# A change to a kernel

A Trainium2 kernel in raw Bass. Each change is traced through the code before it is run; then its result is given, and at the end why.

## The inputs

From the reference program:

~~~python
kernel_name = 'mk_prb_d1_jaxref_r4_88d2cc'
~~~

The reference program's inputs, by name, type and shape:

~~~text
L0_attn_x: float32 [16, 512, 256]
L0_attn_Wq: float32 [256, 256]
L0_attn_Wk: float32 [256, 256]
L0_attn_Wv: float32 [256, 256]
L0_attn_Wo: float32 [256, 256]
L0_attn_qn_w: float32 [16]
L0_attn_kn_w: float32 [16]
L0_ffn_centroids: float32 [8, 256]
L0_ffn_ln_g: float32 [256]
L0_ffn_ln_b: float32 [256]
L0_ffn_w1: float32 [8, 256, 1024]
L0_ffn_b1: float32 [8, 1024]
L0_ffn_w2: float32 [8, 1024, 256]
L0_ffn_b2: float32 [8, 256]
~~~

## The kernel

This version passes the check below. Parts that the changes do not touch are left out, as marked.

~~~python
import numpy as np
import concourse.bass as bass
from concourse import mybir
from contextlib import ExitStack
F32 = mybir.dt.float32
F32R = mybir.dt.float32r
BF16 = mybir.dt.bfloat16
I32 = mybir.dt.int32
U32 = mybir.dt.uint32
ALU = mybir.AluOpType
ACT = mybir.ActivationFunctionType
AX = mybir.AxisListType
B, N, D = 16, 512, 256
H, DH = 16, 16
E, F = 8, 1024
T = B * N
C = T // E
P = 128
NT = T // P
CH = N // P
KD = D // P
# ... lines 22 to 27 left out
BITS = 3
CAND = 2 ** BITS - 1
LOW_BITS = 14
HIGH_STEPS = (32 - LOW_BITS) // BITS
LOW_STEPS = -(-LOW_BITS // BITS)
STEPS = HIGH_STEPS + LOW_STEPS
# ... lines 34 to 37 left out
PRODUCTS = ((0, 0), (0, 1), (1, 0))
HS = 32
PERIODS = 8
# ... lines 41 to 50 left out
def build(nc, a, out):
    with ExitStack() as ctx:
        k = {}
        for name, shape, dt in (("ident", [P, P], F32), ("gain", [P, KD], F32), ("offset", [P, KD], F32),
                                ("order_rows", [P, NT], I32), ("eps_ln", [P, CH], F32), ("half", [P, 2 * CH], F32)):
# ... lines 56 to 77 left out
            block.vector(vector_program)
            block.gpsimd(gpsimd_program)
def scored(at):
    if at == 2 * (B - SCORE_FROM):
        return B - 1
    return SCORE_FROM + at // 2 if at in range(0, 2 * (B - 1 - SCORE_FROM), 2) else None
# ... lines 84 to 95 stand in the diff
    return squares_at(nb, u) + 2
def ordered(at):
    return {ORDER: (0, 1), ORDER + 1: (2, 3, 4), ORDER + 2: (5, 6, 7)}.get(at, ())
def attention_and_routing(nc, a, out, k, ctx):
    x_batch = a["x"].rearrange("b (c p) d -> b p c d", p=P)
    out_batch = out.rearrange("(b c p) d -> b p c d", c=CH, p=P)
# ... lines 102 to 105 left out
    def sb2(name, shape, dt, later):
        with nc.sbuf_tensor(name, shape, dt) as first:
            pass
        return first, sb(f"{name}_{later[0]}", shape, later[1])
    def ps(name, shape):
        return ctx.enter_context(nc.psum_tensor(name, shape, F32))
    def sem(name):
        return ctx.enter_context(nc.semaphore(name))
    ctx.enter_context(nc.allow_low_precision(reason="integers of at most P are exact in bfloat16"))
    w_act = {n: [sb2(f"w{n}{i}", [P, KD, D], F32R, ("act", F32)) for i in range(2)] for n in "qk"}
    w = {n: [sb(f"w{n}{i}", [P, KD, D], F32R) for i in range(2)] for n in "vo"}
    for n in "qk":
        w[n] = [first for first, _ in w_act[n]]
# ... lines 119 to 123 left out
    cent = sb("cent", [P, KD, E])
    centg = sb("centg", [P, KD, 32])
    oc = sb("oc", [P, E])
    xb = [sb(f"xb{i}", [P, CH, D]) for i in range(XB)]
# ... lines 128 to 138 left out
    xh = [sb(f"xh{i}", [P, KD, N], F32R) for i in range(2)]
    xl = [sb(f"xl{i}", [P, KD, N], F32R) for i in range(2)]
# ... lines 141 to 149 left out
    stack = {n: [sb(f"st{n}{u}", [P, 4, N], F32R) for u in range(2)] for n in "qk"}
# ... lines 151 to 155 left out
    oT = [first for first, _ in oT_hid]
    rden = [sb(f"rden{i}", [P, 16]) for i in range(2)]
    otok = sb("otok", [P, 16, 32])
    onf = sb("onf", [P, N])
    onh = sb("onh", [P, 2, N], F32R)
    onl = sb("onl", [P, 2, N], F32R)
    ao = [sb(f"ao{i}", [P, 2, D]) for i in range(2)]
# ... lines 163 to 167 left out
    ones_h = sb("ones_h", [P, P], BF16)
    below = sb("below", [P, P], BF16)
# ... lines 170 to 173 left out
    part_cnt = sb("part_cnt", [P, CAND], BF16)
    gem = sb("gem", [P, CAND])
    gt = sb("gt", [P, NT], BF16)
    gt_cnt = sb("gt_cnt", [P, 1], BF16)
    eq = sb("eq", [P, NT], BF16)
# ... lines 179 to 183 left out
    sel = sb("sel", [P, NT], BF16)
    taken = sb("taken", [P, NT])
    sel_last = sb("sel_last", [P, NT], BF16)
# ... lines 187 to 192 left out
    iota = sb("iota", [P, P])
    iota_h = sb("iota_h", [P, NT], BF16)
    S = [ps(f"S{i}", [P, 2, N]) for i in range(2)]
    pv = ps("pv", [P, N])
    W = [ps(f"W{i}", [P, N]) for i in range(2)]
    R = ps("R", [P, N])
    c_w = {n: sem(f"c_load_{n}") for n in "qkvo"}
    c_const, c_hi, c_lo, c_wq, c_flag, c_gain, c_offb, c_oc, c_ocs, c_dve, c_pool, c_below, c_pv = (
        sem(f"c_{n}") for n in ("const", "hi", "lo", "wq", "flag", "gain", "offb", "oc", "ocs", "dve", "pool", "below", "pv"))
    c_xh = [sem(f"c_xh{m}") for m in range(2)]
    c_x0, c_ssq, c_lg, c_rs = (sem(f"c_{n}") for n in ("x0", "ssq", "lg", "rs"))
    s_x = [sem(f"s_x{i}") for i in range(XB)]
    s_bn, s_mv, s_ve, s_rstd, s_v2, s_rstd2, s_xn, s_turn, s_xT, s_sc, s_sT, s_sm, s_score, s_xh, s_xl = (
        sem(f"s_{n}") for n in ("bn", "mv", "ve", "rstd", "v2", "rstd2", "xn", "turn", "xT", "sc", "sT", "sm", "score", "xh", "xl"))
    s_proj, s_raw, s_sq, s_ssq, s_lg, s_rs, s_rk, s_rsq, s_rq, s_full, s_hi, s_lo = (
# ... lines 208 to 221 stand in the diff
                     for i in range(HOT)] for j in range(2))
    hot_p, hot_t = ([h.rearrange("p (t q s) -> p t q s", t=COLS // 2, s=2) for h in hs] for hs in (hot_p, hot_t))
    hot_e = [xb[0][:, i, :].bitcast(BF16).rearrange("p (t q s) -> p t q s", t=COLS // 2, s=2) for i in range(2)]
    iota_r = xb[0][:, 2, 0:P].bitcast(BF16).rearrange("p (q s) -> p q s", s=2)
    word = xb[0][:, 0:2, :].rearrange("p c d -> p (c d)").bitcast(I32)
    part = xb[1][:, 0:2, :].rearrange("p c d -> p (c d)").bitcast(I32)
    low = xb[2][:, 0:2, :].rearrange("p c d -> p (c d)").rearrange("p (e t) -> p e t", e=E)
    high_key, low_key = R[:, 5 * NT:6 * NT], R[:, 6 * NT:7 * NT]
# ... lines 230 to 234 left out
    def load_first_x(e, half):
        at = slice(2 * half, 2 * half + 2)
        e.dma_start(xb[0][:, at, :], x_batch[0][:, at, :]).then_inc((s_x[0], c_x0)[half], 16)
    def put_part(e, nb, u, n, part):
        i = "qk".index(n)
# ... lines 240 to 249 left out
    def stack_rows(e, u, n, part, r):
        src = parts_dram[u, "qk".index(n), part].rearrange("(p e d) n -> e d p n", e=2, d=DH)
# ... lines 252 to 254 left out
    def get_stack(e, nb, u):
        if nb:
            e.wait_ge(s_qk, HS * (nb - 1) + 16 * u + 16)
        half = 16 * (2 * nb + u + 1)
        e.wait_ge(s_part["k", "hi"], half)
        stack_rows(e, u, "k", 0, 0)
        stack_rows(e, u, "k", 0, 2)
        e.wait_ge(s_part["k", "lo"], half)
        stack_rows(e, u, "k", 1, 1)
        e.wait_ge(s_part["q", "hi"], half)
        stack_rows(e, u, "q", 0, 0)
        stack_rows(e, u, "q", 0, 1)
        e.wait_ge(s_part["q", "lo"], half)
# ... lines 268 to 294 left out
    def sync_program(e, x):
# ... lines 296 to 301 left out
        e.dma_start(land["o"], a["wo"]).then_inc(c_w["o"], 16)
# ... lines 303 to 321 left out
    def turn_x(e, m, d):
# ... lines 323 to 325 left out
        elif m >= 2:
            e.wait_ge(s_sT, m)
        to = S[m][:, d, :] if m < 2 else R[:, :]
        for c in range(CH):
            ins = e.transpose(to[:, c * P:(c + 1) * P], xb[m % XB][:, c, d * P:(d + 1) * P], k["ident"][:, :])
        ins.then_inc(s_turn, 1)
    def score_x(e, m):
# ... lines 333 to 335 left out
        elif m == 1:
            e.wait_ge(s_sT, 1)
        for d in range(KD):
            for j in range(4):
                ins = e.matmul(R[32 * j:32 * j + 32, 0:P], centg[:, d, :],
# ... lines 341 to 343 left out
    def project_qk(e, nb, i):
        u, n = i // 2, "qk"[i % 2]
        e.wait_ge(s_xl, 1 if nb == 0 else 2 * nb + 2)
        if i >= 2:
            e.wait_ge(s_raw, 4 * nb + turn_of(nb, i) - 1)
        elif nb >= 3:
            e.wait_ge(s_ao, 2 * (nb - 3) + i + 1)
        elif nb:
            e.wait_ge(s_v, 2 * (nb - 1) + i + 1)
        for j in range(6):
            d, (pw, px) = j // 3, PRODUCTS[j % 3]
            if nb == 0 and j == 3:
                e.wait_ge(s_xl, 2)
# ... lines 357 to 362 stand in the diff
        for c in range(2):
            at = (2 * i + c) * P
            for j in range(6):
                d, (px, pw) = j // 3, PRODUCTS[j % 3]
                ins = e.matmul(W[i][:, c * D:(c + 1) * D], (xh, xl)[px][nb % 2][:, d, at:at + P], w["v"][pw][:, d, :],
                               start=(j == 0), stop=(j == 5))
        ins.then_inc(s_vp, 1)
    def project_o(e, b, i):
        e.wait_ge(s_onl, 2 * b + 2)
        if b + 2 < B:
            e.wait_ge(s_v, 2 * (b + 2) + i + 1)
        else:
            e.wait_ge(s_ao, 2 * (b - 1) + i + 1)
        for c in range(2):
            at = (2 * i + c) * P
            for j in range(6):
                u, (px, pw) = j // 3, PRODUCTS[j % 3]
                ins = e.matmul(W[i][:, c * D:(c + 1) * D], (onh, onl)[px][:, u, at:at + P], w["o"][pw][:, u, :],
                               start=(j == 0), stop=(j == 5))
        ins.then_inc(s_wo, 1)
    def heads(e, b, hs):
        n = HS * b + hs
        u, g, c, i = hs // 16, hs // 8 % 2, hs // 2 % 4, hs % 2
        p = 2 * g + i
        if hs % 16 == 0:
            e.wait_ge(s_stack[u], 192 * (b + 1))
        if n >= 2:
            e.wait_ge(s_exp, n - 1)
        for h in range(2):
            ins = e.matmul(S[n % 2][:, h, :], stack["k"][u][64 * h:64 * h + 64, p, c * P:(c + 1) * P],
                           stack["q"][u][64 * h:64 * h + 64, p, :], start=True, stop=True)
        ins.then_inc(s_qk, 1)
    def weigh(e, t):
        b, u, g, c = t // 16, t // 8 % 2, t // 4 % 2, t % 4
        e.wait_ge(s_exp, 2 * t + 2)
        if t % 16 == 0:
            e.wait_ge(s_v, 2 * b + 2)
        if c == 0 and t:
            e.wait_ge(s_oT, t // 4)
        if t == 0:
            e.wait_ge(c_ocs, 1)
        for j in range(4):
            ins = e.matmul(pv[32 * j:32 * j + VW, :], v[b % 2][:, c, 8 * u + 4 * g + j, :],
                           prob[(2 * t + j // 2) % RING][:, j % 2, :], start=(c == 0), stop=(c == 3))
        ins.then_inc(s_pv, 1)
    def shift_tensor(e, n, u):
# ... lines 409 to 411 left out
                e.wait_ge(g_red, 16 * n + i - 1)
            for h in range(2):
                ins = e.matmul(S[i % 2][:, h, :], stack["q"][u][64 * h:64 * h + 48, p, c * P:(c + 1) * P],
                               stack["k"][u][64 * h:64 * h + 48, p, :], start=True, stop=True)
            ins.then_inc(g_mm, 1)
        e.wait_ge(g_neg, n + 1)
# ... lines 418 to 442 stand in the diff
            ins = e.matmul(R[:, 0:2 * NT], hot_p[i % HOT][:, t // 2, :, t % 2], hot_t[i % HOT][:, t // 2, :, t % 2],
                           start=(i == 0 and t == 0), stop=(i == PERIODS - 1 and t == COLS - 1))
        ins.then_inc(r_order, 1)
    def tensor_program(e, x):
        e.wait_ge(c_const, 16 * CONSTS)
        turn_x(e, 0, 0)
        turn_x(e, 0, 1)
        for i in (1, 0, 3, 2):
            e.wait_ge(c_hi, 2 - i % 2)
            e.wait_ge(c_lo, 2 - i % 2)
            project_qk(e, 0, i)
# ... lines 454 to 457 left out
        project_v(e, 0, 0)
        project_v(e, 0, 1)
# ... lines 460 to 462 left out
        for d in range(KD):
            ins = e.matmul(pv[:, 0:E], offb[:, d, :], cent[:, d, :], start=(d == 0), stop=(d == KD - 1))
        ins.then_inc(c_oc, 1)
        project_qk(e, 1, 0)
        project_qk(e, 1, 1)
# ... lines 468 to 475 left out
        for b in range(B):
            nb = b + 1
            for kk in range(PERIODS):
                at = PERIODS * b + kk
                if kk % 4 == 0:
                    with e.If(needed > 0):
                        u = kk // 4
                        e.wait_ge(s_stack[u], 192 * (b + 1))
                        if b or u:
                            e.wait_ge(s_exp, 4 * at)
                        shift_tensor(e, 2 * b + u, u)
                lean = at >= PERIODS * (B - 1) - 2
                heads(e, b, 4 * kk)
                if not lean:
                    heads(e, b, 4 * kk + 1)
                if at:
                    weigh(e, 2 * at - 2)
                if lean:
                    heads(e, b, 4 * kk + 1)
                    heads(e, b, 4 * kk + 2)
                if at:
                    weigh(e, 2 * at - 1)
                if scored(at - 3) is not None:
                    score_x(e, scored(at - 3))
                for i in ordered(at - 1):
                    order_tensor(e, i)
                if at == PERIODS * B - 2:
                    x["turn"](e, 0, 0)
# ... lines 504 to 526 stand in the diff
        for fc in range(1, NFC):
            x["layer_up"](e, 0, fc)
            if fc == 3:
                x["turn"](e, 1, 0)
                x["turn"](e, 1, 1)
        e.wait_ge(x["f_nf"], 2)
        project_o(e, B - 1, 0)
        project_o(e, B - 1, 1)
    def evict_xT(e, m, d):
        e.wait_ge(s_turn, 2 * m + d + 1)
        if m >= XRING:
            e.wait_ge(s_xl, 2 * (m - XRING) + 2)
        e.activation(xT[m % XRING][:, d, :], R[:, :], ACT.Copy).then_inc(s_xT, 1)
    def round_first(e, m):
        for d in range(KD):
            e.wait_ge(s_turn, 2 * m + d + 1)
            e.activation(xh[m][:, d, :], S[m][:, d, :], ACT.Copy).then_inc(c_xh[m], 1)
    def keep_first(e, m):
        for d in range(KD):
            e.wait_ge(s_xl, 2 * m + d + 1)
            e.activation(xT[m][:, d, :], S[m][:, d, :], ACT.Copy).then_inc(s_xT, 1)
    def first_square(e, n):
        e.wait_ge(s_raw, 2 - n)
        e.activation(sq[:, n, :], raw[0][:, n, :], ACT.Square).then_inc(s_sq, 1)
    def first_inverse_rms(e, n):
        at = slice(32 * n, 32 * n + 32)
# ... lines 553 to 570 left out
    def evict_o(e, b, i):
        e.wait_ge(s_wo, 2 * b + i + 1)
        if b:
            e.wait_ge(s_out[i], 16 * b)
        e.activation(ao[i][:, :, :].rearrange("p c d -> p (c d)"), W[i][:, :], ACT.Copy).then_inc(s_ao, 1)
    def put_out(e, b, i):
        e.wait_ge(s_ao, 2 * b + i + 1)
        e.dma_start(out_batch[b][:, 2 * i:2 * i + 2, :], ao[i][:, :, :]).then_inc(s_out[i], 16)
    def softmax(e, n):
        e.wait_ge(s_qk, n + 1)
        if n >= RING:
            e.wait_ge(s_pv, (n - RING) // 2 + 1)
        e.activation(prob[n % RING][:, :, :], S[n % 2][:, :, :], ACT.Exp).then_inc(s_exp, 1)
    def scalar_program(e, x):
# ... lines 585 to 608 left out
        for b in range(B):
            nb = b + 1
            for kk in range(PERIODS):
                at = PERIODS * b + kk
                if scored(at - 2) is not None:
                    evict_xT(e, scored(at - 2), 0)
                if scored(at - 3) is not None:
# ... lines 616 to 632 stand in the diff
            put_out(e, B - 1, i)
    def moments(e, m):
        e.wait_ge(s_x[m % XB], 16 * (m // XB + 1))
        if m >= 2:
            e.wait_ge(s_mv, m - 1)
        for c in range(CH):
# ... lines 639 to 665 left out
    def split_first(e, m):
        for d in range(KD):
            e.wait_ge(c_xh[m], d + 1)
            e.tensor_tensor(xl[m][:, d, :], S[m][:, d, :], xh[m][:, d, :].bitcast(F32), ALU.subtract).then_inc(s_xl, 1)
# ... lines 670 to 679 left out
    def keep_score(e, m):
# ... lines 681 to 683 left out
        e.transpose(sT[:, :, :].rearrange("p c e -> p (c e)"), R[:, 0:P]).then_inc(s_sT, 1)
# ... lines 685 to 691 left out
        e.tensor_tensor(scores[:, :, CH * m:CH * (m + 1)].rearrange("p e c -> p c e"), sm[:, :, :],
                        oc[:, :].unsqueeze(1).broadcast_to([P, CH, E]), ALU.add).then_inc(s_score, 1)
    def turn_raw(e, nb, i):
        u, n = i // 2, i % 2
        e.wait_ge(s_proj, 4 * nb + turn_of(nb, i) + 1)
        if nb:
            e.wait_ge(s_full, 2 * (2 * (nb - 1) + u) + 2)
        e.transpose(raw[u][:, n, :], W[n][:, :]).then_inc(s_raw, 1)
# ... lines 700 to 715 left out
    def copy_v(e, nb, i):
        e.wait_ge(s_vp, 2 * nb + i + 1)
        if nb >= 2:
            e.wait_ge(s_pv, 16 * (nb - 1))
        e.tensor_copy(v[nb % 2][:, 2 * i:2 * i + 2, :, 0:DH],
                      W[i][:, :].rearrange("p (c h d) -> p c h d", c=2, h=H)).then_inc(s_v, 1)
    def denominators(e, b, q):
        n = 4 * b + q
        e.wait_ge(s_pv, 4 * n + 4)
        if n >= 2:
            e.wait_ge(s_otok, n - 1)
        e.transpose(oT[n % 2][:, :, :].rearrange("p r w -> p (r w)"), pv[:, :]).then_inc(s_oT, 1)
        e.wait_ge(s_oT, n + 1)
        e.reciprocal(rden[n % 2][:, :], oT[n % 2][:, :, DH]).then_inc(s_rden, 1)
    def turn_o(e, b, u):
        n = 2 * b + u
        e.wait_ge(s_otok, 2 * n + 2)
        if n:
            e.wait_ge(s_onl, n)
        e.transpose(onf[:, :], otok[:, :, :].rearrange("p r w -> p (r w)")).then_inc(s_on, 1)
# ... lines 736 to 748 left out
    def split_scores(e):
        words = scores[:, :, :].rearrange("p e t -> p (e t)")
        e.wait_ge(s_score, B)
        e.tensor_scalar(word, words.bitcast(I32), 31, 1, ALU.arith_shift_right, ALU.logical_shift_right).then_inc(r_split, 1)
        e.wait_ge(r_split, 1)
        e.tensor_tensor(word, word, words.bitcast(I32), ALU.bitwise_xor).then_inc(r_split, 1)
        e.wait_ge(r_split, 2)
        e.tensor_scalar(part, word, LOW_BITS, None, ALU.arith_shift_right).then_inc(r_split, 1)
        e.wait_ge(r_split, 3)
        e.tensor_scalar(words, part, UNIT, None, ALU.mult).then_inc(r_split, 1)
        e.tensor_scalar(word, word, 2 ** LOW_BITS - 1, None, ALU.bitwise_and).then_inc(r_split, 1)
        e.wait_ge(r_split, 5)
        e.tensor_copy(low[:, :, :].rearrange("p e t -> p (e t)"), word).then_inc(r_split, 1)
    def ask(e, ex, i):
        n = STEPS * ex + i
        if i == 0:
            if ex == 0:
                e.wait_ge(r_split, 6)
            else:
                e.wait_ge(r_sel, 2 * ex)
            e.scalar_tensor_tensor(high_key, taken[:, :], TAKEN, scores[:, ex, :], ALU.mult, ALU.add).then_inc(r_key, 1)
            e.memset(best[:, :], START).then_inc(r_key, 1)
            e.wait_ge(r_key, 4 * ex + 2)
        elif i == HIGH_STEPS:
            e.wait_ge(r_best, n)
            e.scalar_tensor_tensor(low_key, high_key, best[:, 0:1], low[:, ex, :], ALU.subtract, ALU.add).then_inc(r_key, 1)
            e.wait_ge(r_key, 4 * ex + 3)
            e.memset(best[:, :], 0.0).then_inc(r_key, 1)
            e.wait_ge(r_key, 4 * ex + 4)
        else:
            e.wait_ge(r_best, n)
        key = high_key if i < HIGH_STEPS else low_key
        e.scalar_tensor_tensor(ge[:, :, :], key.unsqueeze(1).broadcast_to([P, CAND, NT]), best[:, 0:1],
                               cand[:, i, :].unsqueeze(2).broadcast_to([P, CAND, NT]), ALU.subtract, ALU.is_ge).then_inc(r_ge, 1)
        e.wait_ge(r_ge, n + 1)
        e.tensor_reduce(part_cnt[:, :], ge[:, :, :], AX.X, ALU.add).then_inc(r_pc, 1)
    def answer(e, ex, i):
        n = STEPS * ex + i
        e.wait_ge(r_cnt, n + 1)
        e.tensor_scalar(gem[:, :], R[:, 0:CAND], float(C), None, ALU.is_ge, ALU.add, accum_out=digit[:, :]).then_inc(r_dg, 1)
        e.wait_ge(r_dg, n + 1)
        e.scalar_tensor_tensor(best[:, :], digit[:, :], STEP[i], best[:, :], ALU.mult, ALU.add).then_inc(r_best, 1)
    def choose(e, ex):
        n = 3 * ex
        e.wait_ge(r_best, STEPS * (ex + 1))
        e.tensor_scalar(gt[:, :], low_key, best[:, 0:1], None, ALU.is_gt).then_inc(r_ch, 1)
        e.tensor_scalar(eq[:, :], low_key, best[:, 0:1], None, ALU.is_equal).then_inc(r_ch, 1)
        e.wait_ge(r_ch, n + 1)
        e.tensor_reduce(gt_cnt[:, :], gt[:, :], AX.X, ALU.add).then_inc(r_ch, 1)
    def choose_ties(e, ex):
        e.wait_ge(r_tie, ex + 1)
        e.tensor_scalar(need[:, :], R[:, 0:1], -1.0, float(C), ALU.mult, ALU.add).then_inc(r_place, 1)
        e.tensor_tensor_scan(csum[:, 1:1 + NT], R[:, 2 * NT:3 * NT], zero[:, :], 0.0, ALU.add, ALU.add).then_inc(r_place, 1)
        e.wait_ge(r_place, 8 * ex + 2)
        e.tensor_tensor(rank[:, :], R[:, NT:2 * NT], csum[:, 0:NT], ALU.add).then_inc(r_place, 1)
        e.wait_ge(r_place, 8 * ex + 3)
        e.scalar_tensor_tensor(tie[:, :], rank[:, :], need[:, 0:1], eq[:, :], ALU.is_lt, ALU.mult).then_inc(r_place, 1)
        e.wait_ge(r_place, 8 * ex + 4)
        e.tensor_tensor(sel[:, :], gt[:, :], tie[:, :], ALU.add).then_inc(r_sel, 1)
        e.wait_ge(r_sel, 2 * ex + 1)
        e.tensor_tensor(taken[:, :], taken[:, :], sel[:, :], ALU.add).then_inc(r_sel, 1)
    def place(e, ex):
        n = 8 * ex + 4
        if ex + 1 < E - 1:
            e.wait_ge(r_cnt, STEPS * (ex + 1) + 1)
        else:
            e.wait_ge(r_rank, E)
        e.tensor_tensor_scan(csum[:, 1:1 + NT], R[:, 2 * NT:3 * NT], zero[:, :], 0.0, ALU.add, ALU.add).then_inc(r_place, 1)
        e.wait_ge(r_place, n + 1)
        e.tensor_tensor(rank[:, :], R[:, NT:2 * NT], csum[:, 0:NT], ALU.add).then_inc(r_place, 1)
        e.wait_ge(r_place, n + 2)
        e.scalar_tensor_tensor(rank[:, :], rank[:, :], float(C * ex), sel[:, :], ALU.add, ALU.mult).then_inc(r_place, 1)
        e.wait_ge(r_place, n + 3)
        e.tensor_tensor(slot[:, :], slot[:, :], rank[:, :], ALU.add).then_inc(r_place, 1)
    def rest(e):
        e.wait_ge(r_sel, 2 * (E - 1))
        e.tensor_scalar(sel_last[:, :], taken[:, :], -1.0, 1.0, ALU.mult, ALU.add).then_inc(r_last, 1)
    def place_rest(e):
        e.wait_ge(r_rank, E)
        e.wait_ge(r_place, 8 * (E - 1))
        e.tensor_tensor_scan(csum[:, 1:1 + NT], R[:, 4 * NT:5 * NT], zero[:, :], 0.0, ALU.add, ALU.add).then_inc(r_last, 1)
        e.wait_ge(r_last, 2)
        e.tensor_tensor(rank_last[:, :], R[:, 3 * NT:4 * NT], csum[:, 0:NT], ALU.add).then_inc(r_last, 1)
        e.wait_ge(r_last, 3)
        e.scalar_tensor_tensor(rank_last[:, :], rank_last[:, :], float(C * (E - 1)), sel_last[:, :], ALU.add, ALU.mult).then_inc(r_last, 1)
        e.wait_ge(r_last, 4)
        e.tensor_tensor(slot_i[:, :], slot[:, :], rank_last[:, :], ALU.add).then_inc(r_last, 1)
        e.wait_ge(r_last, 5)
        e.tensor_scalar(slot_div[:, :], slot_i[:, :], P.bit_length() - 1, None, ALU.logical_shift_right).then_inc(r_last, 1)
        e.tensor_scalar(slot_i[:, :], slot_i[:, :], P - 1, None, ALU.bitwise_and).then_inc(r_last, 1)
        e.wait_ge(r_last, 6)
        e.tensor_copy(slot_t[:, :], slot_div[:, :]).then_inc(r_last, 1)
        e.wait_ge(r_last, 7)
        e.tensor_copy(slot_p[:, :], slot_i[:, :]).then_inc(r_last, 1)
    def order_columns(e, i):
        def pair(t, n):
            return t[:, COLS * i:COLS * (i + 1)].rearrange("p (t s) -> p t s", s=2).unsqueeze(2).broadcast_to([P, COLS // 2, n, 2])
        def rows(n):
            return iota_r[:, 0:n, :].unsqueeze(1).broadcast_to([P, COLS // 2, n, 2])
        if i == 0:
            e.wait_ge(r_last, 9)
            e.wait_ge(r_iota, 2)
        if i >= HOT:
            e.wait_ge(r_order, i - HOT + 1)
        if i >= 2:
            e.wait_ge(r_hot, i - 1)
        e.tensor_tensor(hot_e[i % 2], rows(NT), pair(slot_t, NT), ALU.is_equal).then_inc(r_eq, 1)
        e.tensor_tensor(hot_p[i % HOT], rows(P), pair(slot_p, P), ALU.is_equal)
        e.wait_ge(r_eq, i + 1)
        e.tensor_scalar(hot_t[i % HOT][:, :, 0:NT, :], hot_e[i % 2], tokens[:, 0:1], None, ALU.mult)
        e.tensor_tensor(hot_t[i % HOT][:, :, NT:2 * NT, :], hot_e[i % 2], pair(iota_h, NT), ALU.mult).then_inc(r_hot, 1)
    def keep_order(e):
        e.wait_ge(r_order, PERIODS)
        e.tensor_copy(slot[:, :], R[:, 0:NT]).then_inc(r_last, 1)
        e.wait_ge(r_last, 10)
        e.scalar_tensor_tensor(k["order_rows"][:, :], R[:, NT:2 * NT], float(P), slot[:, :], ALU.mult, ALU.add).then_inc(r_kept, 1)
    def vector_program(e, x):
# ... lines 866 to 868 left out
        e.memset(pv[:, :], 0.0).then_inc(c_pv, 1)
# ... lines 870 to 888 left out
        turn_raw(e, 0, 1)
# ... lines 890 to 892 left out
        turn_raw(e, 0, 0)
# ... lines 894 to 896 left out
        turn_raw(e, 0, 3)
        first_rest(e, 1)
        turn_raw(e, 0, 2)
        turn_back(e, 0, 0, "q")
        first_rest(e, 0)
        copy_v(e, 0, 0)
        split_first(e, 1)
        copy_v(e, 0, 1)
        e.wait_ge(c_oc, 1)
        e.tensor_copy(oc[:, :], pv[:, 0:E]).then_inc(c_ocs, 1)
# ... lines 907 to 910 left out
        turn_raw(e, 1, 0)
# ... lines 912 to 915 left out
        turn_back(e, 0, 1, "k")
        turn_back(e, 0, 1, "q")
        for b in range(B):
            nb = b + 1
            for kk in range(PERIODS):
                at = PERIODS * b + kk
# ... lines 922 to 927 stand in the diff
                if ex is not None and i == 0 and ex:
                    choose_ties(e, ex - 1)
                if ex is not None and i == 1 and ex:
                    place(e, ex - 1)
                if ex is not None and ex < E - 1:
                    if i:
                        answer(e, ex, i - 1)
                    if i < STEPS:
                        ask(e, ex, i)
                    else:
                        choose(e, ex)
                if ex == E - 1 and i == 0:
# ... lines 940 to 949 stand in the diff
                    norm_x(e, scored(at - 1))
                    second_variance(e, scored(at - 1))
                if scored(at - 3) is not None:
                    keep_score(e, scored(at - 3))
# ... lines 954 to 962 stand in the diff
                    turn_o(e, b, 0)
                if b and kk == 0:
                    denominators(e, b - 1, 3)
                if kk in (2, 4, 6):
                    denominators(e, b, kk // 2 - 1)
# ... lines 968 to 971 left out
                if at == ORDER - PERIODS:
                    e.tensor_copy(iota_h[:, :], iota[:, 0:NT]).then_inc(r_iota, 1)
                    e.tensor_copy(iota_r, iota[:, :].unsqueeze(2).broadcast_to([P, P, 2])).then_inc(r_iota, 1)
# ... lines 975 to 995 left out
    def first_power(e, m):
# ... lines 997 to 999 left out
        e.tensor_tensor(rstd[m % 2][:, :], veps[m % 2][:, :], k["half"][:, 0:CH], ALU.pow).then_inc(s_rstd, 1)
    def second_power(e, m):
# ... lines 1002 to 1004 left out
        e.tensor_tensor(rstd2[m % 2][:, :], var2[m % 2][:, :], k["half"][:, 0:CH], ALU.pow).then_inc(s_rstd2, 1)
    def split_x(e, nb):
        src, i = xT[nb % XRING], nb % 2
        e.wait_ge(s_xT, 2 * nb + 2)
        if nb >= 2:
            e.wait_ge(s_vp, 2 * (nb - 1))
        e.tensor_copy(xh[i][:, :, :], src[:, :, :]).then_inc(s_xh, 1)
        e.wait_ge(s_xh, nb - 1)
        for d in range(KD):
            e.tensor_tensor(xl[i][:, d, :], src[:, d, :], xh[i][:, d, :].bitcast(F32), ALU.subtract).then_inc(s_xl, 1)
    def square(e, nb, i):
        u, n = i // 2, i % 2
        e.wait_ge(s_raw, 4 * nb + turn_of(nb, i) + 1)
        if 2 * nb + u:
            e.wait_ge(s_ssq, 2 * nb + u)
        e.tensor_tensor(sq[:, n, :], raw[u][:, n, :], raw[u][:, n, :], ALU.mult).then_inc(s_sq, 1)
    def scale_qk(e, nb, u):
        n = 2 * nb + u
        q, kk = (raw[u][:, i, :].rearrange("p (r d) -> p r d", d=DH) for i in range(2))
# ... lines 1024 to 1029 left out
        q, kk = (raw[0][:, i, :].rearrange("p (r d) -> p r d", d=DH) for i in range(2))
# ... lines 1031 to 1038 left out
    def split_qk(e, nb, u):
        half = 2 * nb + u
        for i, n in ((1, "k"), (0, "q")):
            done = 2 * half + 2 - i
            e.wait_ge(s_full, done)
            if half:
                e.wait_ge(s_part[n, "hi"], 16 * half)
            e.tensor_copy(hi[:, i, :], full[:, i, :]).then_inc(s_hi, 1)
            e.wait_ge(s_hi, done)
            if half:
                e.wait_ge(s_part[n, "lo"], 16 * half)
            e.tensor_tensor(lo[:, i, :], full[:, i, :], hi[:, i, :].bitcast(F32), ALU.subtract).then_inc(s_lo, 1)
    def divide(e, b, q):
        n, g = 4 * b + q, q % 2
        e.wait_ge(s_rden, n + 1)
        if n >= 2:
            e.wait_ge(s_on, n // 2)
        e.tensor_tensor(otok[:, :, DH * g:DH * (g + 1)], oT[n % 2][:, :, 0:DH],
                        rden[n % 2][:, :].unsqueeze(2).broadcast_to([P, 16, DH]), ALU.mult).then_inc(s_otok, 1)
    def split_o(e, b, u):
        n = 2 * b + u
        e.wait_ge(s_on, n + 1)
        if b:
            e.wait_ge(s_wo, 2 * b)
        e.tensor_copy(onh[:, u, :], onf[:, :]).then_inc(s_onh, 1)
        e.wait_ge(s_onh, n + 1)
        e.tensor_tensor(onl[:, u, :], onf[:, :], onh[:, u, :].bitcast(F32), ALU.subtract).then_inc(s_onl, 1)
    def gpsimd_program(e, x):
        e.memset(k["eps_ln"][:, :], LN_EPS)
        e.memset(k["half"][:, :], -0.5).then_inc(c_below, 1)
# ... lines 1069 to 1075 left out
        e.memset(below[:, :], 1.0).then_inc(c_below, 1)
        e.wait_ge(c_below, 2)
        e.affine_select(out=below[:, :], in_=below[:, :], compare_op=ALU.is_ge, fill=0.0,
# ... lines 1079 to 1082 left out
        square(e, 0, 3)
        square(e, 0, 2)
        second_power(e, 1)
        scale_qk(e, 0, 1)
        square(e, 1, 0)
        split_qk(e, 0, 1)
        for b in range(B):
            nb = b + 1
            for kk in range(PERIODS):
                at = PERIODS * b + kk
                if scored(at) is not None:
# ... lines 1094 to 1103 stand in the diff
                for u in range(2):
                    if nb < B and squares_at(nb, u) + 1 == at:
                        scale_qk(e, nb, u)
                if nb < B and (back_at(nb, 0) + 1 == at):
                    split_qk(e, nb, 0)
                if nb == B and kk == 2:
# ... lines 1110 to 1129 left out
    tiles = dict(xT=xT, xb=xb, xh=xh, xl=xl, stack=stack, prob=prob, sq=sq, full=full, hi=hi, lo=lo,
                 act=[later for n in "qk" for _, later in w_act[n]], w1=[later for _, later in xT_w1],
                 nT=[later for _, later in raw_nT], v_hid=v1_hid, prob_hid=[later for _, later in prob_hid],
                 oT_hid=[later for _, later in oT_hid],
                 scores=scores, onh=onh, onl=onl, flat=flat, S=S, pv=pv, W=W, R=R,
                 s_xl=s_xl, s_sc=s_sc, s_vp=s_vp, s_ssq=s_ssq, s_lo=s_lo, s_part=s_part, s_exp=s_exp, s_oT=s_oT, s_wo=s_wo,
                 s_pv=s_pv, s_ao=s_ao, s_out=s_out, s_raw=s_raw, s_full=s_full, s_rsq=s_rsq, r_key=r_key, r_order=r_order,
                 r_kept=r_kept)
    return tiles, dict(sync=sync_program, tensor=tensor_program, scalar=scalar_program, vector=vector_program,
                       gpsimd=gpsimd_program)
def experts(nc, a, out, k, ctx, t):
# ... lines 1141 to 1147 left out
    def sem(name):
        return ctx.enter_context(nc.semaphore(name))
# ... lines 1150 to 1156 left out
    order = k["order_rows"]
# ... lines 1158 to 1183 left out
    f_const, f_one = sem("f_const"), sem("f_one")
    f_w1, f_w2, f_w1h, f_w1l, f_w2h, f_w2l = (sem(f"f_{n}") for n in ("w1", "w2", "w1h", "w1l", "w2h", "w2l"))
    f_b2 = [sem(f"f_b2{i}") for i in range(2)]
    f_g = [sem(f"f_g{u}") for u in range(G)]
    f_bn, f_mv, f_std, f_zs, f_zv, f_turn, f_nf, f_nh, f_nl, f_base = (
        sem(f"f_{n}") for n in ("bn", "mv", "std", "zs", "zv", "turn", "nf", "nh", "nl", "base"))
    f_up, f_act, f_hh, f_hv, f_hl, f_dn, f_y = (sem(f"f_{n}") for n in ("up", "act", "hh", "hv", "hl", "dn", "y"))
    f_out = [sem(f"f_out{u}") for u in range(2)]
    def load_w1(e, ex):
        if ex:
            e.wait_ge(f_w1l, SPLITS * ex)
        else:
            e.wait_ge(t["s_xl"], 2 * B)
# ... lines 1197 to 1199 left out
    def load_w2(e, ex):
        if ex:
            e.wait_ge(f_w2l, SPLITS * ex)
        else:
            e.wait_ge(t["r_order"], PERIODS)
        for i in range(2):
            e.dma_start(w2raw[i].rearrange("p (c d) -> p c d", d=D), a["w2"][ex][:, 4 * i:4 * i + 4, :]).then_inc(f_w2, 16)
    def load_b2(e, ex):
        if ex == 0:
            e.wait_ge(t["r_key"], 4 * (E - 1))
        if ex >= 2:
            e.wait_ge(f_base, 4 * (2 * (ex - 2) + 1) + 4)
        e.dma_start(b2[ex % 2], a["b2"][ex:ex + 1].broadcast_to([P, D])).then_inc(f_b2[ex % 2], 16)
# ... lines 1213 to 1215 left out
    def sync_program(e):
        load_w2(e, 0)
        for ex in range(E):
# ... lines 1219 to 1222 left out
        for u in range(2):
            e.wait_ge(t["s_out"][u], 16 * B)
            e.wait_ge(f_out[u], 16 * CH * E)
    def turn(e, n, d):
# ... lines 1227 to 1231 left out
        if n == 0:
            if d == 0:
                e.wait_ge(t["r_kept"], 1)
            else:
                e.wait_ge(t["s_ao"], 2 * B - 3)
        if n == 1 and d:
            e.wait_ge(t["s_oT"], 4 * B)
# ... lines 1239 to 1241 left out
    def layer_up(e, n, fc):
# ... lines 1243 to 1248 left out
        elif j % 2 == 0:
            e.wait_ge(t["s_exp"], HS * B - 1 + j // 2)
# ... lines 1251 to 1255 left out
    def layer_down(e, n, c, fc):
        if fc == 0 and CH * n + c >= 2:
            e.wait_ge(f_y, CH * n + c - 1)
        elif fc == 0 and c == 0:
            e.wait_ge(t["s_ao"], 2 * B)
# ... lines 1261 to 1264 left out
        for i, (ph, pw) in enumerate(PRODUCTS):
# ... lines 1266 to 1290 left out
    def round_w2(e, ex, i):
        if i == 0:
# ... lines 1293 to 1295 left out
            else:
                e.wait_ge(t["s_vp"], 2 * B)
# ... lines 1298 to 1312 left out
    def gelu(e, n, fc):
# ... lines 1314 to 1319 left out
        if fc % 2:
# ... lines 1321 to 1323 left out
            elif n:
                e.wait_ge(t["s_wo"], 2 * B)
# ... lines 1326 to 1359 left out
        ins = e.bn_stats(st[:, c, :], g[n % G][:, c, :])
# ... lines 1361 to 1399 left out
        u, ex = n % G, n // U
# ... lines 1401 to 1418 left out
    def split_hid(e, n, fc):
# ... lines 1420 to 1422 left out
        else:
# ... lines 1424 to 1426 left out
            elif n:
                e.wait_ge(t["s_wo"], 2 * B)
# ... lines 1429 to 1565 left out
~~~

## The check

Each version is built for the chip and then run in the instruction-level simulator with its race detector on. The run must end, and the outputs must be finite and agree with the reference within bounds. A version can fail by a data race, a semaphore race, a deadlock, NaN or inf, wrong values, a read of memory that it has not written, or a refusal by the build. The simulator fills memory that was never written with NaN and refuses most reads of bytes that still belong to an earlier tile.

## Change 1, to the kernel above

~~~diff
--- before.py
+++ after.py
@@ -84,12 +84,14 @@
 def routed(at):
     ex, i = divmod(at - ROUTE, ROUNDS)
     return (ex, i) if 0 <= ex < E else (None, None)
-def qk_at(nb, i):
-    return PERIODS * (nb - 2) + 6 + i if i < 2 else PERIODS * (nb - 1) + i - 2
+def lower(ex, i):
+    return ex * (STEPS - 1) + min(i, STEPS - 1) + 1
+def qk_at(nb, u):
+    return PERIODS * (nb - 1) + (1 if u else -1)
 def turn_of(nb, i):
     return i if nb else i ^ 1
-def v_at(nb, i):
-    return PERIODS * (nb - 1) + 2 + i
+def v_at(nb):
+    return PERIODS * (nb - 1) + 3
 def squares_at(nb, u):
     return PERIODS * (nb - 1) + (1, 5)[u]
 def back_at(nb, u):
@@ -208,14 +210,14 @@
         sem(f"s_{n}") for n in ("proj", "raw", "sq", "ssq", "lg", "rs", "rk", "rsq", "rq", "full", "hi", "lo"))
     s_part = {(n, part): sem(f"s_part_{n}_{part}") for n in "qk" for part in ("hi", "lo")}
     s_stack = [sem(f"s_stack{u}") for u in range(2)]
-    s_vp, s_v, s_qk, s_exp, s_pv, s_oT, s_rden, s_otok, s_on, s_onh, s_onl, s_wo, s_ao = (
-        sem(f"s_{n}") for n in ("vp", "v", "qk", "exp", "pv", "oT", "rden", "otok", "on", "onh", "onl", "wo", "ao"))
+    s_vp, s_v, s_qk, s_exp, s_pv, s_oT, s_rden, s_otok, s_on, s_onh, s_onl, s_wo, s_ao, s_vp_turn, s_wo_turn = (
+        sem(f"s_{n}") for n in ("vp", "v", "qk", "exp", "pv", "oT", "rden", "otok", "on", "onh", "onl", "wo", "ao", "vp_turn", "wo_turn"))
     s_out = [sem(f"s_out{i}") for i in range(2)]
     g_mm, g_red, g_neg, g_turn, g_shf, g_shh, g_shl, g_out, g_in = (
         sem(f"g_{n}") for n in ("mm", "red", "neg", "turn", "shf", "shh", "shl", "out", "in"))
-    r_split, r_key, r_ge, r_pc, r_cnt, r_dg, r_best, r_ch, r_tie, r_sel, r_rank, r_place, r_last, r_iota, r_eq, r_hot, r_order, r_kept = (
+    r_split, r_key, r_ge, r_pc, r_cnt, r_dg, r_best, r_ch, r_tie, r_sel, r_rank, r_place, r_last, r_iota, r_eq, r_hot, r_order, r_kept, r_lower = (
         sem(f"r_{n}") for n in ("split", "key", "ge", "pc", "cnt", "dg", "best", "ch", "tie", "sel", "rank", "place", "last",
-                                "iota", "eq", "hot", "order", "kept"))
+                                "iota", "eq", "hot", "order", "kept", "lower"))
     land = {n: xT[6 + i][:, 0, :].rearrange("p (d f) -> p d f", d=KD) for i, n in enumerate("qkvo")}
     offb = onf[:, 0:KD * P].rearrange("p (d f) -> p d f", d=KD)
     hot_p, hot_t = ([xT[8 + i // 2][:, i % 2, :].bitcast(BF16) if j == 0 else xT[6 + i // 2][:, i % 2, :].bitcast(BF16)
@@ -357,6 +359,58 @@
             ins = e.matmul(W[i % 2][:, :], w[n][pw][:, d, u * P:(u + 1) * P], (xh, xl)[px][nb % 2][:, d, :],
                            start=(j == 0), stop=(j == 5))
         ins.then_inc(s_proj, 1)
+    def project_qk_steps(e, nb, u, half, steps):
+        if half == 0 and steps[0] == 0:
+            e.wait_ge(s_xl, 2 * nb + 2)
+            if u:
+                e.wait_ge(s_raw, 4 * nb + 2)
+            elif nb >= 3:
+                e.wait_ge(s_ao, 2 * (nb - 3) + 2)
+            else:
+                e.wait_ge(s_v, 2 * (nb - 1) + 2)
+        for j in steps:
+            d, (pw, px) = j // 3, PRODUCTS[j % 3]
+            for r, g in ((0, half), (1, 1 - half)):
+                rows = slice(64 * r, 64 * r + 64)
+                ins = e.matmul(W[g][:, :], w["qk"[g]][pw][rows, d, u * P:(u + 1) * P], (xh, xl)[px][nb % 2][rows, d, :],
+                               start=(half == 0 and j == 0), stop=(half == 1 and j == 5))
+        if half and steps[-1] == 5:
+            ins.then_inc(s_proj, 2)
+    def project_v_steps(e, nb, c, turn, steps):
+        if turn == 0 and c == 0:
+            e.wait_ge(s_xl, 2 * nb + 2)
+            e.wait_ge(s_raw, 4 * nb + 4)
+        elif turn and steps[0] == 0:
+            e.wait_ge(s_vp_turn, 2 * (nb - 1) + c + 1)
+        for j in steps:
+            d, (px, pw) = j // 3, PRODUCTS[j % 3]
+            for r, g in ((0, turn), (1, 1 - turn)):
+                rows, at = slice(64 * r, 64 * r + 64), (2 * g + c) * P
+                ins = e.matmul(W[g][:, c * D:(c + 1) * D], (xh, xl)[px][nb % 2][rows, d, at:at + P], w["v"][pw][rows, d, :],
+                               start=(turn == 0 and j == 0), stop=(turn == 1 and j == 5))
+        if turn == 0:
+            ins.then_inc(s_vp_turn, 1)
+        elif c and steps[-1] == 5:
+            ins.then_inc(s_vp, 2)
+    def project_o_steps(e, b, c, turn, steps):
+        if turn == 0 and c == 0:
+            e.wait_ge(s_onl, 2 * b + 2)
+            if b + 2 < B:
+                e.wait_ge(s_v, 2 * (b + 2) + 2)
+            else:
+                e.wait_ge(s_ao, 2 * b)
+        elif turn and steps[0] == 0:
+            e.wait_ge(s_wo_turn, 2 * b + c + 1)
+        for j in steps:
+            u, (px, pw) = j // 3, PRODUCTS[j % 3]
+            for r, g in ((0, turn), (1, 1 - turn)):
+                rows, at = slice(64 * r, 64 * r + 64), (2 * g + c) * P
+                ins = e.matmul(W[g][:, c * D:(c + 1) * D], (onh, onl)[px][rows, u, at:at + P], w["o"][pw][rows, u, :],
+                               start=(turn == 0 and j == 0), stop=(turn == 1 and j == 5))
+        if turn == 0:
+            ins.then_inc(s_wo_turn, 1)
+        elif c and steps[-1] == 5:
+            ins.then_inc(s_wo, 2)
     def project_v(e, nb, i):
         e.wait_ge(s_xl, 2 * nb + 2)
         e.wait_ge(s_raw, 4 * nb + 3 + i if nb else 4)
@@ -418,25 +472,31 @@
         e.transpose(S[0][0:32, 0, 0:P], mx[:, :, :, :].rearrange("p a b c -> p (a b c)"), k["ident"][:, :]).then_inc(g_turn, 1)
         e.wait_ge(g_shl, n + 1)
         e.wait_ge(g_in, 64 * (n + 1))
-    def route_tensor(e, ex, i):
-        if i == 0 and ex:
-            if ex < E - 1:
-                e.wait_ge(r_pc, STEPS * ex + 1)
-            else:
-                e.wait_ge(r_last, 1)
-            e.matmul(R[:, NT:2 * NT], below[:, :], sel[:, :], start=True, stop=True)
-            e.matmul(R[:, 2 * NT:3 * NT], ones_h[:, :], sel[:, :], start=True, stop=True).then_inc(r_rank, 1)
-        if ex == E - 1:
-            e.matmul(R[:, 3 * NT:4 * NT], below[:, :], sel_last[:, :], start=True, stop=True)
-            e.matmul(R[:, 4 * NT:5 * NT], ones_h[:, :], sel_last[:, :], start=True, stop=True).then_inc(r_rank, 1)
+    def route_tensor(e, ex, i, r=None):
+        rows = slice(0, P) if r is None else slice(64 * r, 64 * r + 64)
+        last = r != 0
+        if r == 1:
+            e.wait_ge(r_lower, lower(ex, i))
+        elif i == 0 and ex == E - 1:
+            e.wait_ge(r_last, 1)
         elif i < STEPS:
             e.wait_ge(r_pc, STEPS * ex + i + 1)
-            e.matmul(R[:, 0:CAND], ones_h[:, :], part_cnt[:, :], start=True, stop=True).then_inc(r_cnt, 1)
         else:
             e.wait_ge(r_ch, 3 * ex + 3)
-            e.matmul(R[:, 0:1], ones_h[:, :], gt_cnt[:, :], start=True, stop=True)
-            e.matmul(R[:, NT:2 * NT], below[:, :], eq[:, :], start=True, stop=True)
-            e.matmul(R[:, 2 * NT:3 * NT], ones_h[:, :], eq[:, :], start=True, stop=True).then_inc(r_tie, 1)
+        def sums(to, what, of):
+            return e.matmul(to, what[rows, :], of[rows, :], start=(r != 1), stop=last)
+        if i == 0 and ex:
+            sums(R[:, NT:2 * NT], below, sel)
+            sums(R[:, 2 * NT:3 * NT], ones_h, sel).then_inc(r_rank, 1)
+        if ex == E - 1:
+            sums(R[:, 3 * NT:4 * NT], below, sel_last)
+            sums(R[:, 4 * NT:5 * NT], ones_h, sel_last).then_inc(r_rank, 1)
+        elif i < STEPS:
+            sums(R[:, 0:CAND], ones_h, part_cnt).then_inc(r_cnt if last else r_lower, 1)
+        else:
+            sums(R[:, 0:1], ones_h, gt_cnt)
+            sums(R[:, NT:2 * NT], below, eq)
+            sums(R[:, 2 * NT:3 * NT], ones_h, eq).then_inc(r_tie, 1)
     def order_tensor(e, i):
         e.wait_ge(r_hot, i + 1)
         for t in range(COLS):
@@ -504,23 +564,47 @@
                     x["turn"](e, 0, 1)
                 if not lean:
                     heads(e, b, 4 * kk + 2)
-                heads(e, b, 4 * kk + 3)
-                for m in (nb, nb + 1):
-                    for i in range(4):
-                        if m < B and qk_at(m, i) == at:
-                            project_qk(e, m, i)
-                for i in range(2):
-                    if nb < B and v_at(nb, i) == at:
-                        project_v(e, nb, i)
-                if b and kk in (4, 5):
-                    project_o(e, b - 1, kk - 4)
+                ex, i = routed(at)
+                route = ex is not None and (ex < E - 1 or i == 0)
+                by_tiles = route and (0 < i < STEPS or ex == 0 and i == 0)
+                half = kk % 2
+                if kk in (0, 1) and nb < B:
+                    heads(e, b, 4 * kk + 3)
+                    project_qk_steps(e, nb, 1, half, range(0, 5))
+                    if by_tiles:
+                        route_tensor(e, ex, i, 0)
+                    project_qk_steps(e, nb, 1, half, range(5, 6))
+                elif kk in (2, 3) and nb < B:
+                    project_v_steps(e, nb, half, 0, range(0, 6))
+                    heads(e, b, 4 * kk + 3)
+                    project_v_steps(e, nb, half, 1, range(0, 4))
+                    if by_tiles:
+                        route_tensor(e, ex, i, 0)
+                    project_v_steps(e, nb, half, 1, range(4, 6))
+                elif kk in (4, 5) and b:
+                    project_o_steps(e, b - 1, half, 0, range(0, 6))
+                    heads(e, b, 4 * kk + 3)
+                    project_o_steps(e, b - 1, half, 1, range(0, 4))
+                    if by_tiles:
+                        route_tensor(e, ex, i, 0)
+                    project_o_steps(e, b - 1, half, 1, range(4, 6))
+                elif kk in (6, 7) and nb + 1 < B:
+                    heads(e, b, 4 * kk + 3)
+                    project_qk_steps(e, nb + 1, 0, half, range(0, 5))
+                    if by_tiles:
+                        route_tensor(e, ex, i, 0)
+                    project_qk_steps(e, nb + 1, 0, half, range(5, 6))
+                else:
+                    heads(e, b, 4 * kk + 3)
+                    by_tiles = False
+                if by_tiles:
+                    route_tensor(e, ex, i, 1)
+                elif route:
+                    route_tensor(e, ex, i)
                 if scored(at - 1) is not None:
                     turn_x(e, scored(at - 1), 0)
                 if scored(at - 2) is not None:
                     turn_x(e, scored(at - 2), 1)
-                ex, i = routed(at)
-                if ex is not None and (ex < E - 1 or i == 0):
-                    route_tensor(e, ex, i)
         weigh(e, 16 * B - 2)
         x["layer_up"](e, 0, 0)
         weigh(e, 16 * B - 1)
@@ -616,17 +700,22 @@
                     evict_xT(e, scored(at - 3), 1)
                     if scored(at - 3) + XB < B:
                         load_x(e, scored(at - 3) + XB)
-                if b and kk in (5, 6):
-                    evict_o(e, b - 1, kk - 5)
+                if b and kk == 6:
+                    evict_o(e, b - 1, 0)
                 softmax(e, 4 * at)
                 for u in range(2):
                     if nb < B and squares_at(nb, u) + 1 == at:
                         inverse_rms(e, nb, u)
                 softmax(e, 4 * at + 1)
-                if b and kk in (5, 6):
-                    put_out(e, b - 1, kk - 5)
+                if b and kk == 6:
+                    evict_o(e, b - 1, 1)
+                if b >= 2 and kk == 0:
+                    put_out(e, b - 2, 1)
+                if b and kk == 7:
+                    put_out(e, b - 1, 0)
                 softmax(e, 4 * at + 2)
                 softmax(e, 4 * at + 3)
+        put_out(e, B - 2, 1)
         x["first_gelus"](e)
         for i in range(2):
             evict_o(e, B - 1, i)
@@ -922,6 +1011,14 @@
                 if kk % 4 == 0:
                     with e.If(needed > 0):
                         shift_vector(e, 2 * b + kk // 4)
+                for m, u in ((nb, 0), (nb, 1)):
+                    if m < B and qk_at(m, u) + 1 == at:
+                        if at:
+                            turn_raw(e, m, 2 * u)
+                        turn_raw(e, m, 2 * u + 1)
+                if nb < B and v_at(nb) + 1 == at:
+                    copy_v(e, nb, 0)
+                    copy_v(e, nb, 1)
                 ex, i = routed(at)
                 if at == ROUTE:
                     split_scores(e)
@@ -940,10 +1037,6 @@
                     rest(e)
                 if ex == E - 1 and i == 1:
                     place_rest(e)
-                for m in (nb, nb + 1):
-                    for i in range(4):
-                        if m < B and qk_at(m, i) + 1 == at:
-                            turn_raw(e, m, i)
                 if scored(at) is not None:
                     moments(e, scored(at))
                 if scored(at - 1) is not None:
@@ -954,9 +1047,6 @@
                 for u in range(2):
                     if nb < B and squares_at(nb, u) == at:
                         sum_squares(e, nb, u)
-                for i in range(2):
-                    if nb < B and v_at(nb, i) + 1 == at:
-                        copy_v(e, nb, i)
                 if b and kk == 1:
                     turn_o(e, b - 1, 1)
                 if kk == 5:
@@ -1094,10 +1184,11 @@
                     first_power(e, scored(at))
                 if scored(at - 1) is not None:
                     second_power(e, scored(at - 1))
-                for m in (nb, nb + 1):
-                    for i in range(4):
-                        if m < B and qk_at(m, i) + 1 == at:
-                            square(e, m, i)
+                for m, u in ((nb, 0), (nb, 1)):
+                    if m < B and qk_at(m, u) + 1 == at:
+                        if at:
+                            square(e, m, 2 * u)
+                        square(e, m, 2 * u + 1)
                 if b and kk == 0:
                     divide(e, b - 1, 3)
                     split_o(e, b - 1, 0)
~~~

### Trace

1. Hunks in order.
   - Helpers: `lower` is new, `qk_at(nb, u)` and `v_at(nb)` get new formulas.
   - Semaphores `s_vp_turn`, `s_wo_turn`, `r_lower`.
   - Three `*_steps` functions: 64-row matmuls into banks W[0], W[1], with increments of 2.
   - `route_tensor` takes `r`: bank R, `r_cnt`, `r_lower`.
   - PE loop: where heads, projections and routing are issued.
   - Scalar loop: `evict_o` and `put_out` move (W, `ao`, `s_out`).
   - Vector: `turn_raw` and `copy_v` move ahead of routing. GpSimd: `square` moves.

2. Schedule. `qk_at(nb,0)` = 8(nb-1)-1, which is kk 7 of b = nb-2. PE runs `project_qk_steps(e, nb + 1, 0, ...)` at kk 6, 7 for b = 0..13, so m = 2..15. nb = 1, u = 0 comes from the prologue's `project_qk(e, 1, 0)` and `(e, 1, 1)`. u = 1 runs at kk 0, 1 with nb = 1..15. Is one `turn_raw` done twice or dropped? The prologue has `turn_raw(e, 1, 0)`; at = 0 skips index 0 through `if at:` and does index 1. All later batches do 0, 1 at kk 0 and 2, 3 at kk 2. GpSimd has the same form, with `square(e, 1, 0)` in its prologue. Counts agree.

3. Sums in `project_qk_steps`. Half 0: rows 0-63 to W[0], rows 64-127 to W[1], both with `start` at j = 0. Half 1: rows 0-63 to W[1], rows 64-127 to W[0], no start, stop at j = 5. W[0] receives both row halves of q, W[1] both of k, six products each. Correct. The last instruction adds 2 to `s_proj`; matmuls finish in order by the Trainium skill's TensorE page, so it covers both banks. The waits for 4nb+1 to 4nb+4 are met by 4nb+2 and 4nb+4.

4. Does a +2 break a rule? The skill's overview speaks of compute semaphores by 1, as against DMA's 16. Every wait is `wait_ge`, so jumping a value is harmless to the logic. A builder refusal would be unknown behaviour; a small residue of risk stays.

5. Row tiles in one bank. The skill's PSUM page warns that different row tiles may not write one bank at once. Half 0 ends with rows 64-127 into W[1]; half 1 opens with rows 0-63 into W[1]. No direct wait stands there. Between them come the next at's `heads`: n = 4at+2 waits `s_exp` ≥ 4at+1, the softmax of head 4at, issued after half 0. Its `s_qk` increment follows half 0 in PE completion order. Ordered. The `lean` order applies only from at = 126, after the last projection at 125.

6. The v steps: turn 0 to turn 1 waits `s_vp_turn` ≥ 2(nb-1)+c+1; for nb = 1 that is 1, then 2, matching one increment per turn 0. From c = 0 turn 1 to c = 1 turn 0, the heads of at+1 close it as in step 5. c = 1's `start` clears bits of the whole bank, but c = 0's sum is complete and data stays. For o, `s_wo_turn` ≥ 2b+c+1 matches likewise from b = 0.

7. W reuse.
   - qk u = 1 waits `s_raw` 4nb+2: both reads of u = 0.
   - v waits `s_raw` 4nb+4.
   - o waits `s_v` 2(b+2)+2; called with b-1 this is batch nb's `copy_v`, done at kk 4. For b = 14 as argument it waits `s_ao` ≥ 28, both evictions of 13.
   - qk u = 0 waits `s_ao` 2(nb-3)+2, or for nb = 2 `s_v` ≥ 4, the copy at at = 4.

   Every writer waits for both banks' readers.

8. Deadlock at kk 2? PE waits `s_raw` 4nb+4 before `heads(4kk+3)`. Vector's `turn_raw` there needs `s_proj` from kk 1 and `s_full` 4(nb-1)+4 from the previous batch. PE's kk 1 finish needs `r_pc` from Vector's kk 1 `ask`, which needs `r_cnt` of kk 0. No edge returns to kk 2. At kk 4, `copy_v` needs `s_vp` from kk 3 and `s_pv` ≥ 16(nb-1), finished by the `weigh` at kk 0. At kk 0, PE's `s_raw` 4nb+2 comes from a `turn_raw` now ahead of routing. `square(nb,2)` waits `s_ssq` 2nb+1, from `sum_squares` at kk 1. No cycle.

9. Routing. STEPS = 6+5 = 11. `r_lower` rises 11 times for ex 0 (i = 0..10), 10 times for each of ex 1 to 6. `lower(0,10)` = 11, `lower(1,1)` = 12, `lower(2,1)` = 22: all match. Does the fallback `by_tiles = False` skip a count used later? It occurs for b = 0 kk 4, 5, before `split_scores` can have all scores, and from b = 14 kk 6. A later split round would need b = 15 kk 4 or 5. ROUTE and ROUNDS are left out; i reaches STEPS, so twelve rounds an expert is the least, and `order_tensor`, which follows the routing, must finish before at 126, where `turn` waits `r_kept`. A split round at 124 would leave no room.

10. The split sum: r = 0 has start and no stop, increments `r_lower`; r = 1 waits it, accumulates, increments `r_cnt`. Only W matmuls lie between, so no `start` clears R. Vector's accesses to R precede `r_pc` and resume after `r_cnt`. Full calls give `r = None`: `last` true, start true. The `r_rank` total is 7+1 = 8 = E, as `place_rest` waits. `i == 0 and ex == E - 1` still waits `r_last` 1; other ex wait `r_pc`.

11. Scalar. `evict_o(b-1,1)` at kk 6 waits `s_out[1]` ≥ 16(b-1), needing `put_out(b-2,1)`, issued at kk 0 of the same b. `evict_o(b-1,0)` needs `put_out(b-2,0)`, at kk 7 of b-1. For i = 1 the puts are 0..13 in the loop, 14 after it, then 15: sixteen. `turn` waits `s_ao` ≥ 29, now given at at = 126 by `evict_o(14,0)` before softmax 504. Its `s_wo` came from PE at 125, so PE's wait at 126 ends.

12. Operands: 64-row F32R slices at partitions 0 and 64 are what `heads` uses; M = 128, N = 512 or 256 stays within a bank. `split_x`, `split_o` and `round_w2` read the same totals of `s_vp` and `s_wo`, now in steps of 2. Nothing new is read before it is written.

13. No fault was found. The riskiest access is the second half's row tile entering the bank that the other row tile just wrote; for q and k, the `e.wait_ge(s_exp, n - 1)` in `heads` closes it. The left-out ROUTE constant and the +2 increments leave some doubt. The forecast is a pass.

Verdict before the run: it passes the check (chance of passing: 79 in 100).

### Result

The version passed the check. It also gave the right result on a Trainium2 chip.

## Why change 1 passed

A near version deadlocked:

~~~text
DeadlockException: Deadlock detected!
simulate(): machine quiescent with 39 timeline(s) still parked — deadlock:
  core 0 I-12167: parked on SemWait { wait: SyncWait { sync_type: semaphore, id: 161, ant_name: Some("s_qk"), wait_mode: sem_ge_imm, wait_value: Some(5), wait_reg: None }, receive_overhead_ns: 8 }
  core 0 I-147: parked on SemWait { wait: SyncWait { sync_type: semaphore, id: 151, ant_name: Some("s_hi"), wait_mode: sem_ge_imm, wait_value: Some(5), wait_reg: None }, receive_overhead_ns: 0 }
[cut]
~~~

From that version to this one (the hunks that bear on the fault; 7 others are left out):

~~~diff
--- before.py
+++ after.py
@@ -1009,5 +1012,5 @@
                     with e.If(needed > 0):
                         shift_vector(e, 2 * b + kk // 4)
-                for m, u in ((nb, 1), (nb + 1, 0)):
+                for m, u in ((nb, 0), (nb, 1)):
                     if m < B and qk_at(m, u) + 1 == at:
                         if at:
@@ -1182,5 +1185,5 @@
                 if scored(at - 1) is not None:
                     second_power(e, scored(at - 1))
-                for m, u in ((nb, 1), (nb + 1, 0)):
+                for m, u in ((nb, 0), (nb, 1)):
                     if m < B and qk_at(m, u) + 1 == at:
                         if at:
~~~

The place that could most easily break is the handover of W[0] and W[1] across the batch boundary: `qk_at(nb, 0)` is 8(nb-1)-1, so the turn that empties the banks falls at 8(nb-1), which is kk 0 of the next b.

The line that keeps it right is `for m, u in ((nb, 0), (nb, 1)):`, in Vector and GpSimd alike. At at = 0 it gives `turn_raw(e, 1, 1)`, which with the prologue's `turn_raw(e, 1, 0)` brings `s_raw` to 6, as `e.wait_ge(s_raw, 4 * nb + 2)` asks.

The near version had `((nb, 1), (nb + 1, 0))`. There `qk_at(nb + 1, 0) + 1` is 8(b+1), which no `at` of loop b (8b to 8b+7) equals, so the loop never turned or squared u = 0; only the prologue's `turn_raw(e, 1, 0)` and `square(e, 1, 0)` ran. `s_raw` stopped at 5. PE had issued heads 0 to 3 and then parked, so `s_qk` stood at 4. The message's `s_qk` ≥ 5 is softmax(4)'s wait. Its `s_hi` ≥ 5 is likely a wait for batch 1's first k half (2·2+2-1 = 5), which also never comes.

The deciding rule is from the code: each wait needs an increment that some iteration really issues. The version also gave the right result on a chip.

The trace in hindsight. Step 2 decided it: it asked whether a `turn_raw` is "done twice or dropped" and counted the prologue, at = 0 and later batches, the very count the near version got wrong.

Step 5 is false in "The `lean` order applies only from at = 126": `PERIODS * (B - 1) - 2` is 118. The q/k steps end at 113, and the o steps at 124 and 125, though lean, still follow `heads` of 4kk+2, so its conclusion stands.

Step 9 rests partly on the left-out ROUTE and ROUNDS. The result settles that doubt, and the builder's acceptance of the +2 increments in step 4.

To carry over. When a software pipeline's stage formula puts the consumer one slot after the producer across a loop boundary, evaluate the consumer's condition at the first and last slot of each outer iteration, on every engine that tests it.
